# A change to a kernel

A Trainium2 kernel in Tile. Each change is traced through the code before it is run; then its result is given, and at the end why.

## The inputs

The reference program's inputs, by name, type and shape:

~~~text
x: float32 [6250, 256]
src: int32 [100000]
dst: int32 [100000]
L0_gnn_W: float32 [256, 256]
L0_mix_w_qkv: float32 [768, 256, 5]
L0_mix_bn_gamma: float32 [768]
L0_mix_bn_beta: float32 [768]
L0_mix_w_dw: float32 [768, 1, 5]
L0_mix_w_pw: float32 [768, 32, 1]
L0_mix_w_res: float32 [256, 512, 1]
L0_mix_b_res: float32 [256]
L0_ffn_W_gat: float32 [256, 16]
L0_ffn_att_src: float32 [4, 4]
L0_ffn_att_dst: float32 [4, 4]
L0_ffn_b_gat: float32 [16]
L0_ffn_ln_gamma: float32 [16]
L0_ffn_ln_beta: float32 [16]
L0_ffn_W1: float32 [4, 256, 512]
L0_ffn_b1: float32 [4, 512]
L0_ffn_W2: float32 [4, 512, 256]
L0_ffn_b2: float32 [4, 256]
L0_ffn_edge_index: int32 [2, 131072]
L1_gnn_W: float32 [2, 256, 256]
L1_gnn_b: float32 [2, 256]
L1_gnn_resW: float32 [256, 256]
L1_gnn_resb: float32 [256]
L1_mix_w_qkv: float32 [1536, 256]
L1_mix_w_out: float32 [256, 512]
L1_mix_b_out: float32 [256]
L1_ffn_gamma: float32 [256]
L1_ffn_beta: float32 [256]
L1_ffn_Wr: float32 [256, 8]
L1_ffn_br: float32 [8]
L1_ffn_W1: float32 [8, 256, 512]
L1_ffn_b1: float32 [8, 512]
L1_ffn_W2: float32 [8, 512, 256]
L1_ffn_b2: float32 [8, 256]
~~~

## The kernel

This version passes the check below. Parts that the changes do not touch are left out, as marked.

~~~python
import math
from contextlib import ExitStack, nullcontext
from types import SimpleNamespace
import concourse.bass as bass
import concourse.tile as tile
from concourse import mybir
from concourse._compat import with_exitstack
F32 = mybir.dt.float32
F32R = mybir.dt.float32r
BF16 = mybir.dt.bfloat16
I32 = mybir.dt.int32
U16 = mybir.dt.uint16
AF = mybir.ActivationFunctionType
ALU = mybir.AluOpType
AX = mybir.AxisListType
# ... lines 16 to 18 left out
PSUM = bass.MemoryType.PSUM
DRAM = bass.MemoryType.DRAM
P = 128
N = 6250
D = 256
NG = 49
NPAD = NG * P
LAST = N - (NG - 1) * P
NB = NG + 1
# ... lines 28 to 30 left out
ATANH_MAX = 0.5 * math.log((1.0 + MAXN32) / (1.0 - MAXN32))
# ... lines 32 to 38 stand in the diff
def chunks(total, size):
    return [(i, min(size, total - i)) for i in range(0, total, size)]
class Env:
    def __init__(self, ctx, tc):
        self.ctx, self.tc, self.nc = ctx, tc, tc.nc
        self.cp = ctx.enter_context(tc.tile_pool(name="consts", bufs=1))
        self.big = ctx.enter_context(tc.tile_pool(name="big", bufs=1))
        self.sp = ctx.enter_context(tc.tile_pool(name="small", bufs=2))
        self.dp = ctx.enter_context(tc.tile_pool(name="dram", bufs=1, space=DRAM))
        nc, cp = self.nc, self.cp
        self.iota = cp.tile([P, P], F32, name="iota")
        nc.gpsimd.iota(self.iota, pattern=[[1, P]], base=0, channel_multiplier=0,
                       allow_small_or_imprecise_dtypes=True)
        part = cp.tile([P, 1], F32, name="part")
        nc.gpsimd.iota(part, pattern=[[0, 1]], base=0, channel_multiplier=1,
                       allow_small_or_imprecise_dtypes=True)
        self.part = part
        self.ident = cp.tile([P, P], F32, name="ident")
        nc.vector.tensor_scalar(self.ident, self.iota, part, None, op0=ALU.is_equal)
        self.step = cp.tile([P, P], F32, name="step")
        nc.vector.tensor_scalar(self.step, self.iota, -1.0, part, op0=ALU.add, op1=ALU.is_equal)
        nc.vector.tensor_tensor(self.step, self.ident, self.step, op=ALU.subtract)
        nc.vector.tensor_scalar(self.step[:, :1], part, P - 1.0, None, op0=ALU.is_equal)
        nc.vector.tensor_scalar(self.step[:1, :1], self.step[:1, :1], 1.0, None, op0=ALU.add)
        nc.vector.tensor_scalar(self.step, self.step, 0.5, None, op0=ALU.mult)
# ... lines 64 to 66 left out
        nc.vector.tensor_scalar(self.valid, part, float(LAST), None, op0=ALU.is_lt)
# ... lines 68 to 79 left out
        shape = list(like.shape)
# ... lines 81 to 97 left out
        self.tc.keep_in_program_order(self.nc.scalar.preload_act_table_set("natural_log_exp_and_others"))
# ... lines 99 to 106 stand in the diff
        nc = self.nc
        ps = pp.tile([P, 4, P], F32, tag=tag, bufs=2, name="tp")[:, :2]
# ... lines 109 to 133 left out
class Bitonic:
    def __init__(self, e, X, pp, F, streams):
        self.e, self.nc, self.X, self.pp, self.F, self.streams = e, e.nc, X, pp, F, streams
        self.cur = {s: 0 for s in streams}
        self.levels = (F * P - 1).bit_length()
        self.hold = {}
# ... lines 140 to 145 left out
        self.cur[s] = 1 - c
# ... lines 147 to 160 left out
        c, F = k - 7, self.F
# ... lines 162 to 170 left out
        for b0, n in chunks(s[1] - s[0], 4):
            ps = self.pp.tile([P, 512], F32, tag="srt", bufs=2, name="srt_ps")
# ... lines 173 to 180 left out
        self.hold[s] = r
# ... lines 182 to 185 left out
        for ps, b0, n in self.hold[s]:
# ... lines 187 to 193 left out
        D, nb = d // P, self.F // P
        at = {b0 + i: ps[:, i * P : (i + 1) * P] for s in self.streams for ps, b0, n in self.hold[s] for i in range(n)}
# ... lines 196 to 203 left out
    def wide(self, d):
        for s in self.streams:
            a, o = self.swap(s)
        F = self.F
        at = F // (2 * d) * 2 * d
# ... lines 209 to 212 left out
        if at < F:
            m = max(0, F - at - d)
            if m:
# ... lines 216 to 222 stand in the diff
            w += [lambda k=k, c=c, s=s: self.stage(s, 1 << c, k) for k in range(1, 7) for c in range(k - 1, -1, -1)]
            w += stages(s, 6) + [lambda s=s: self.turn(s, 8)]
        for k in range(8, self.levels + 1):
            top = k - 8
# ... lines 227 to 244 stand in the diff
        self.T = self.C + NG * run
        assert self.C % max(run, 1) == 0
        self.F = -(-self.T // P) * P
        nb = self.F // P
        self.streams = [(0, (nb + 1) // 2), ((nb + 1) // 2, nb)]
    def space(self, wp):
        self.X = [wp.tile([P, self.F], F32, name=f"{self.name}_X{i}") for i in range(2)]
    def load_edges(self, t, ap, fill, most):
        nc, C = self.e.nc, self.C
# ... lines 254 to 261 left out
    def prepare(self, wp, key_ap, other_ap, n_act=0):
        e, C, nc = self.e, self.C, self.e.nc
        X = self.X
# ... lines 265 to 280 left out
        nc, C = self.e.nc, self.C
        n_act = n_act // 8 * 8 if n_act < C else C
# ... lines 283 to 286 left out
    def count(self, wp, pp, deg, n_act=0):
        e, C, nc = self.e, self.C, self.e.nc
        n_act = n_act // 8 * 8 if n_act < C else C
        ps = [pp.tile([P, NG], F32, tag="srt", bufs=2, name=f"deg_ps{i}") if m else None
              for i, m in enumerate((n_act, C - n_act))]
# ... lines 292 to 297 left out
            og = wp.tile([P, NG, 8], BF16, tag="og", bufs=2, name="og")
# ... lines 299 to 304 left out
                        ol = wp.tile([P, 4, P], BF16, tag="ola", bufs=2, name="ol")
# ... lines 306 to 308 left out
                ol = wp.tile([P, P, 8], BF16, tag="s_t", bufs=2, name="ol")
# ... lines 310 to 320 left out
                d = pp.tile([P, NG], F32, tag="srt", bufs=2, name="runs_ps")
# ... lines 322 to 329 left out
        at = len(more) / (len(w) + 1)
        mixed, j = [], 0
# ... lines 332 to 343 left out
    def pads(self, wp, pp, deg):
        e, C, T, F, nc = self.e, self.C, self.T, self.F, self.e.nc
        X = self.X[0].bitcast(I32)
        ps = pp.tile([P, NG], F32, tag="srt", bufs=2, name="cnt_ps")
        nc.tensor.matmul(ps, e.ones, deg, start=True, stop=True)
        need_i = wp.tile([P, NG], I32, tag="need_i", name="need_i")
        nc.vector.tensor_scalar(need_i, ps, -1.0, None, op0=ALU.mult)
# ... lines 351 to 356 stand in the diff
            nc.vector.tensor_scalar(at, e.iota[:, :NG], 256.0, -256.0 * NG, op0=ALU.mult, op1=ALU.add)
            nc.vector.tensor_tensor(at, at, need[:, 1], op=ALU.mult)
# ... lines 359 to 366 left out
        nc, C = self.e.nc, self.C
# ... lines 368 to 372 left out
    def mark(self):
        X = self.X[0].bitcast(I32)
# ... lines 375 to 381 stand in the diff
        w += [(lambda i=i: count[i](), 2.0) for i in range(-(-self.C // 8) + 1)]
        if self.run:
            return w + [lambda: self.pads(wp, pp, deg)] + self.sort(pp) + [lambda: self.finish(wp)]
# ... lines 385 to 398 stand in the diff
        self.gidx, self.dl = K, other[:, :T]
        self.gts = wp.tile([1, T], I32, tag=f"{self.name}_lg", name=f"{self.name}_gts")
        nc.vector.tensor_scalar(self.gts, K[:1], 21, 63, op0=ALU.logical_shift_right, op1=ALU.bitwise_and)
        nc.vector.tensor_scalar(dl, K, 13, 255, op0=ALU.logical_shift_right, op1=ALU.bitwise_and)
        nc.vector.tensor_copy(self.dl, dl)
        nc.vector.tensor_scalar(K, K, 8191, None, op0=ALU.bitwise_and)
    def save_rows(self):
        X = self.X[self.net.cur[self.streams[0]]].bitcast(I32)
# ... lines 407 to 412 stand in the diff
            self.gts[0:1, t : t + n], engines=list(engines), min_val=0, max_val=NG,
            skip_runtime_bounds_check_because="groups are below 49, or 49 for tiles that are none")
# ... lines 415 to 421 left out
class Tiles:
    run = 1
    def __init__(self, e, wp, kept, kept_g, name, t0, T):
        self.e, self.T = e, T
        t = wp.tile([P, 2, T], F32, name=f"{name}_kept")
        e.nc.sync.dma_start(t, kept[:, :, t0 : t0 + T])
        self.gidx, self.dl = t[:, 0].bitcast(I32), t[:, 1]
        self.gts = wp.tile([1, T], I32, name=f"{name}_gts")
        e.nc.sync.dma_start(self.gts, kept_g[:, t0 : t0 + T])
# ... lines 431 to 437 stand in the diff
    def __init__(self, e, name, n_edges):
        super().__init__(e, name, n_edges)
        self.bins = NG - self.LOW, NG * self.LOW
        self.T = self.C + self.bins[0]
        self.F = -(-(self.C + sum(self.bins)) // P) * P
        self.low0 = self.F - self.C - self.bins[1]
        self.trash = ((self.bins[0] << 21) | (128 << 13) | N)
        cp, dp = e.cp, e.dp
# ... lines 446 to 449 left out
        self.kept_l = dp.tile([P, 2, self.F - self.low0], BF16, name=f"{name}_kept_l")
        self.kept_s = dp.tile([P, self.F - self.low0], F32, name=f"{name}_kept_s")
    def temp(self, wp, shape, dt=I32):
        return wp.tile(shape, dt, tag="s_t", bufs=2, name="s_t")
    def prepare(self, wp, key_ap, other_ap, n_act=0):
        nc, C = self.e.nc, self.C
        key, code = (self.X[i].bitcast(I32)[:, :C] for i in (1, 0))
        t0, t1 = (self.temp(wp, [P, self.F - self.low0])[:, :C] for _ in range(2))
# ... lines 458 to 463 left out
        nc.vector.scalar_tensor_tensor(code, key, 2.0, t0, op0=ALU.mult, op1=ALU.subtract)
# ... lines 465 to 469 left out
        nc.vector.tensor_scalar(t1, oth, 7, None, op0=ALU.arith_shift_right)
# ... lines 471 to 476 left out
        nc.vector.tensor_tensor(t1, t1, code, op=ALU.bitwise_xor)
        nc.vector.tensor_tensor(t1, t1, t0, op=ALU.bitwise_and)
        nc.vector.tensor_tensor(code, code, t1, op=ALU.bitwise_xor)
    def begin_pairs(self, pp):
        self.pairs_ps = pp.tile([self.LOW, NG], F32, tag="srt", bufs=2, name="pairs_ps")
        self.counted = 0
    def end_pairs(self, wp):
        self.pairs = wp.tile([self.LOW, NG], F32, name="pairs")
        self.e.nc.vector.tensor_copy(self.pairs, self.pairs_ps)
    def count_pairs(self, wp, iota8, og, c0, n):
        nc, C = self.e.nc, self.C
        o = wp.tile([P, NG, 8], BF16, tag="og2", bufs=2, name="og2")
# ... lines 489 to 494 left out
    def pads(self, wp, pp, deg):
        e, C, F, nc, L = self.e, self.C, self.F, self.e.nc, self.LOW
        H, B = self.bins[0], sum(self.bins)
        ps = pp.tile([P, 512], F32, tag="srt", bufs=2, name="cnt_ps")
        nc.tensor.matmul(ps[:, :NG], e.ones, deg, start=True, stop=True)
        ps2 = pp.tile([P, 512], F32, tag="srt", bufs=2, name="cnt2_ps")
        for g in range(L):
            sel = wp.tile([L, P], F32, tag="og2", bufs=2, name="pairs_sel")
# ... lines 503 to 505 left out
        ni = wp.tile([P, B], I32, tag="ola", bufs=2, name="bins_i")
# ... lines 507 to 527 left out
        for b0, w in chunks(self.bins[1], P):
# ... lines 529 to 531 left out
        X = self.X[0].bitcast(I32)
# ... lines 533 to 540 left out
        nc, T, low = self.e.nc, self.T, slice(self.low0, self.F)
        K, o = K.bitcast(I32), other.bitcast(I32)
        t0, t1 = (self.temp(wp, [P, self.F - self.low0]) for _ in range(2))
        nc.vector.tensor_scalar(o[:, low], K[:, low], 15, 4095, op0=ALU.logical_shift_right, op1=ALU.bitwise_and)
        same = t1.bitcast(F32)
# ... lines 546 to 554 left out
        K, o, dl = K[:, :T], o[:, :T], other[:, :T]
        nc.vector.tensor_scalar(o, K, 21, 63, op0=ALU.logical_shift_right, op1=ALU.bitwise_and)
        gts = wp.tile([1, T], I32, tag=f"{self.name}_lg", name=f"{self.name}_gts")
# ... lines 558 to 561 left out
        nc.vector.tensor_scalar(K, K, 8191, None, op0=ALU.bitwise_and)
        nc.vector.tensor_scalar(K, K, float(N), None, op0=ALU.min)
# ... lines 564 to 567 left out
        self.main = Tiles(self.e, wp, self.kept, self.kept_g, f"{self.name}_m", 0, self.HIGH_TILES)
    def rest(self, wp):
        return Tiles(self.e, wp, self.kept, self.kept_g, f"{self.name}_r", self.HIGH_TILES, self.T - self.HIGH_TILES)
    def more(self, i):
        return self.e.nc.values_load(self.n_tiles[:, i : i + 1], min_val=0, max_val=self.F,
                                     skip_runtime_bounds_check_because="the sort has as many tiles")
class Pairs:
    def __init__(self, srt):
        self.e, self.srt = srt.e, srt
        self.blocks = srt.e.dp.tile([(srt.F + 1) * P, P], F32, name="pair_blocks")
    def clear(self, wp):
        z = wp.tile([P, P], F32, name="pair_z")
        self.e.nc.vector.memset(z, 0.0)
# ... lines 581 to 607 stand in the diff
                nc.vector.scalar_tensor_tensor(o[:, i], prev[0], same[:, t + i : t + i + 1], s.ps[:, i],
# ... lines 609 to 616 left out
    def sums(self, wp, pp, tag, table, acc):
# ... lines 618 to 634 left out
        def end():
            for k in range(2):
# ... lines 637 to 639 left out
                for i in range(L):
# ... lines 641 to 647 stand in the diff
        self.work = [w if isinstance(w, tuple) else (w, 1.0) for w in work]
        self.per = sum(w for _, w in self.work) / max(steps, 1)
        self.goal = self.done = 0.0
        self.at = 0
    def step(self):
        self.goal += self.per
        while self.at < len(self.work) and self.done + self.work[self.at][1] / 2 <= self.goal + 1e-6:
            f, w = self.work[self.at]
            with self.tc.high_priority(offset=self.ahead) if self.ahead else nullcontext():
                f()
            self.done += w
            self.at += 1
    def finish(self):
        while self.at < len(self.work):
# ... lines 662 to 670 stand in the diff
    for t in range(srt.T):
        with e.tc.high_priority(offset=ahead):
# ... lines 673 to 700 left out
def layernorm_terms(e, name):
    mv = e.cp.tile([P, NG, 2], F32, tag="ln_mv", name=f"{name}_mv")
    rs = e.cp.tile([P, NG], F32, tag="ln_rs", name=f"{name}_rs")
    nb = e.cp.tile([P, NG], F32, tag="ln_nb", name=f"{name}_nb")
    return mv, rs, nb
def layernorm_finish(e, mv, rs, nb):
    e.rsqrt(rs, mv[:, :, 1], bias=EPS)
    e.nc.vector.scalar_tensor_tensor(nb, mv[:, :, 0], -1.0, rs, op0=ALU.mult, op1=ALU.mult)
# ... lines 709 to 920 left out
    def finish(self, c4):
        e, nc = self.e, self.e.nc
        rn = self.wp.tile([P, NG], F32, name="m_rn")
        e.rsqrt(rn, self.ss, floor=1e-30)
        nc.vector.tensor_tensor(c4, self.ss, rn, op=ALU.mult)
        nc.scalar.activation(c4, c4, AF.Tanh)
        nc.vector.tensor_scalar(c4, c4, MAXN, None, op0=ALU.min)
        nc.vector.tensor_tensor(c4, c4, rn, op=ALU.mult)
def layer0_first(e, a, srts, router, pairs):
# ... lines 930 to 936 left out
    table = e.dp.tile([NPAD, D], F32, name="table0")
    mv, rs, nb = layernorm_terms(e, "ln0")
    with e.tc.tile_pool(name="p0", bufs=1) as wp, e.tc.tile_pool(name="p0_ps", bufs=1, space=PSUM) as pp:
        e.signs = Signs(e, wp)
        f = wp.tile([P, NG], F32, name="log_f")
        tscale = wp.tile([P, NG], F32, name="tscale")
        s_src.space(wp)
# ... lines 944 to 950 stand in the diff
                load_nodes(e, acc[:, g0 : g0 + n], a["x"], g0, n)
# ... lines 952 to 957 stand in the diff
            ss = w0.tile([P, NG], F32, name="xn_ss")
            nc.vector.tensor_tensor(ss, rs, rs, op=ALU.mult)
            nc.vector.scalar_tensor_tensor(ss, mv[:, :, 1], float(D), ss, op0=ALU.mult, op1=ALU.mult)
# ... lines 961 to 969 stand in the diff
            nc.vector.reciprocal(f, f)
            nc.vector.tensor_tensor(tscale, deg_s, f, op=ALU.mult)
            e.log_table()
            net = Interleave(s_src.sort(pp), 4 * NG)
            for g in range(NG):
                nc.scalar.activation(acc[:, g], acc[:, g], AF.Identity, bias=nb[:, g : g + 1], scale=rs[:, g : g + 1])
                e.transpose2(hT[:, g], acc[:, g], pp, tag="agg")
                net.step()
# ... lines 978 to 987 stand in the diff
            net.finish()
            s_src.finish(wp)
# ... lines 990 to 1005 stand in the diff
# ... lines 1006 to 1031 left out
class Router:
    CH = 80
    def __init__(self, e, srt):
        self.e, self.srt = e, srt
        self.slots = srt.F * P
        assert srt.n == self.slots
        dram = lambda shape, name: e.dp.tile(shape, F32, name=name)
        self.table = dram([NPAD, 20], "gat_table")
        self.target = dram([NPAD, 4], "gat_target")
        self.at_first = dram([self.slots + NPAD, 4], "gat_first")
        self.sums = dram([self.slots + 1, 24], "gat_sums")
        self.carried = dram([NPAD + 2 * P, 24], "gat_carried")
        self.writes = []
        self.first_i = e.cp.tile([P, NG], I32, name="gat_first_i")
        self.last_i = e.cp.tile([P, NG], I32, name="gat_last_i")
        self.used = e.cp.tile([1, 1], I32, name="gat_used")
    def clear(self, wp):
        nc = self.e.nc
        z = wp.tile([P, 512], F32, name="gat_z")
        nc.vector.memset(z, 0.0)
# ... lines 1052 to 1059 stand in the diff
        v = self.carried[:].rearrange("(p r) c -> p r c", p=P)
        nc.sync.dma_start(v, none[:, None, :].to_broadcast(list(v.shape)))
# ... lines 1062 to 1314 left out
class Experts:
# ... lines 1316 to 1328 left out
    def run(self, xs, yT, gates, g0, n):
# ... lines 1330 to 1340 left out
        for x in range(E + 1):
# ... lines 1342 to 1351 left out
            if prev is not None:
                for j in range(n):
                    ps = pp.tile([P, 512], F32, tag="o", bufs=3, name="o_ps")
                    for hb in range(4):
                        nc.tensor.matmul(ps[:, :D], prev[:, hb, j * P : (j + 1) * P], self.w2[:, 4 * (x - 1) + hb],
                                         start=(hb == 0), stop=(hb == 3))
# ... lines 1358 to 1369 stand in the diff
        nc = e.nc
        self.out = e.dp.tile([NPAD, 4 * D], F32, name="f0_out")
        self.b1 = wp.tile([P, 16], F32, name="f0_b1")
        nc.sync.dma_start(self.b1, a["f0_b1"])
        self.b2 = wp.tile([P, 4, D], F32, name="f0_b2")
        nc.sync.dma_start(self.b2, row_bc(a["f0_b2"].rearrange("x d -> (x d)"), 4 * D))
    def work(self):
        w, old = [], None
        for x in range(4):
            w.append((lambda x=x: self.weights(x), 0.0))
            for g0, n in chunks(NG, 2):
                s = SimpleNamespace(x=x, g0=g0, n=n)
                for hb in range(4):
                    w.append((lambda s=s, hb=hb: self.hidden(s, hb), n))
                    if old is not None and hb % 2 and hb // 2 < old.n:
                        w.append((lambda s=old, j=hb // 2: self.result(s, j), 2.0))
                old = s
        return w + [(lambda s=old, j=j: self.result(s, j), 2.0) for j in range(old.n)]
# ... lines 1388 to 1404 left out
    def result(self, s, j):
        nc = self.e.nc
        ps = self.pp.tile([P, D], F32, tag="o", bufs=2, name="f0_o")
        for hb in range(4):
            nc.tensor.matmul(ps, s.hid[:, hb, j * P : (j + 1) * P], s.w2[:, hb], start=(hb == 0), stop=(hb == 3))
# ... lines 1410 to 1421 stand in the diff
    inv_d = e.cp.tile([P, NG], F32, name="inv_d")
    gates = e.cp.tile([P, NG, 4], F32, name="gates0")
    mv, rs, nb = layernorm_terms(e, "ln1")
    yT = acc[:, :NG].rearrange("p g (k n) -> p g k n", k=2)
    wp = ctx.enter_context(e.tc.tile_pool(name="p2", bufs=1))
    with e.tc.tile_pool(name="p2a", bufs=1) as w0, e.tc.tile_pool(name="p2_ps", bufs=1, space=PSUM) as pp:
        router.weights(wp, a)
        ex = Experts0(e, w0, pp, yT, a)
        before = e.tc.tile_pool(name="p2p", bufs=1)
        w1 = before.__enter__()
# ... lines 1432 to 1434 left out
        for g0, n in chunks(NG, 7):
            gs = slice(g0, g0 + n)
# ... lines 1437 to 1443 stand in the diff
                y = w1.tile([P, D], F32, tag="y", bufs=2, name="y")
                normalize(e, y, xs, g, rs, nb)
# ... lines 1446 to 1467 left out
    wp1 = ctx.enter_context(e.tc.tile_pool(name="l1", bufs=1, reuse_waits="tile"))
    pp1 = ctx.enter_context(e.tc.tile_pool(name="l1_ps", bufs=1, space=PSUM))
# ... lines 1470 to 1473 left out
    with e.tc.tile_pool(name="p2t", bufs=1) as w0:
# ... lines 1475 to 1480 left out
        with e.tc.tile_pool(name="p2d", bufs=1, reuse_waits="tile") as w1, e.tc.tile_pool(name="p2d_ps", bufs=1, space=PSUM) as pp:
# ... lines 1482 to 1527 left out
class Conv1:
    def __init__(self, e, wp, pp, a, acc, xs, deg, inv):
        self.e, self.wp, self.pp, self.acc, self.xs, self.deg, self.inv = e, wp, pp, acc, xs, deg, inv
        self.tables = [e.dp.tile([NPAD, D], F32, name=f"table1_{l}") for l in range(2)]
        self.kept = e.dp.tile([NPAD, D], F32, name="kept")
        self.xT = xs.rearrange("p g (k n) -> p g k n", k=2)
        self.kept_xT = e.dp.tile([P, NG * D], F32, name="kept_xT")
        self.w = wp.tile([P, 3, 2, D], F32, name="g1_w")
        e.nc.sync.dma_start(self.w, a["g1_W"].rearrange("(t k p) o -> p t k o", p=P, k=2))
# ... lines 1537 to 1540 left out
    def first(self, g, x):
# ... lines 1542 to 1546 left out
        nc.scalar.activation(self.acc[:, g], ps, AF.Copy, scale=self.deg[:, g : g + 1])
        self.write(0, g)
# ... lines 1549 to 1558 stand in the diff
        self.deg2 = wp.tile([P, NG], F32, name="g1_deg2")
        nc.vector.tensor_tensor(self.deg2, self.deg, self.deg, op=ALU.mult)
# ... lines 1561 to 1569 left out
    def product(self, xT, w, bias):
        nc = self.e.nc
        ps = self.pp.tile([P, D], F32, tag="mm", bufs=2, name="g1_ps")
        for k in range(2):
            nc.tensor.matmul(ps, xT[:, k], w[:, k], start=(k == 0), stop=False)
        r = slice(32 * bias, 32 * bias + 1)
        nc.tensor.matmul(ps, self.e.ones[r], self.bias[r], start=False, stop=True)
        return ps
    def residual(self, l, g):
        nc = self.e.nc
        if l == 0:
            ps = self.product(self.xT[:, g], self.w[:, 2], 0)
            nc.vector.scalar_tensor_tensor(self.acc[:, g], ps, self.inv[:, g : g + 1], self.acc[:, g],
                                           op0=ALU.mult, op1=ALU.add)
        else:
            xT = self.wp.tile([P, 2, P], F32, tag="g1_xT", bufs=2, name="g1_xT")
            self.e.transpose2(xT, self.xs[:, g], self.pp)
            nc.scalar.activation(self.xs[:, g], self.product(xT, self.w[:, 2], 1), AF.Copy)
    def result(self, g):
        e, nc = self.e, self.e.nc
        x = self.wp.tile([P, D], F32, tag="rows", bufs=12, name="g1_x")
        nc.sync.dma_start(x, by_group(self.kept, g, 1)[:, 0])
        xT = self.wp.tile([P, 2, P], F32, tag="g1_xT", bufs=2, name="g1_xT")
        e.transpose2(xT, self.acc[:, g], self.pp)
        ps = self.pp.tile([P, D], F32, tag="mm", bufs=2, name="g1_ps")
        for k in range(2):
            nc.tensor.matmul(ps, xT[:, k], self.w[:, 1, k], start=(k == 0), stop=(k == 1))
# ... lines 1597 to 1605 stand in the diff
        m = wp.tile([P, 2, 16], F32, name="a_wm")
        nc.vector.tensor_reduce(m, self.wkv, axis=AX.X, op=ALU.add)
        nc.vector.tensor_scalar(m, m, 1.0 / 64, None, op0=ALU.mult)
# ... lines 1609 to 1617 stand in the diff
        wp, nc = self.wp, self.e.nc
# ... lines 1619 to 1627 stand in the diff
        for h in range(8):
# ... lines 1629 to 1631 left out
    def normalize(self, s):
        e, nc, st = self.e, self.e.nc, s.st
# ... lines 1634 to 1645 left out
    def matrix(self):
# ... lines 1647 to 1661 left out
        for k in range(2):
            ps = pp.tile([P, 512], F32, tag="kv", bufs=2, name="a_G_ps")
# ... lines 1664 to 1676 stand in the diff
    E = 8
    T = -(-2 * N // P) + 8
    TRASH = NPAD
    def __init__(self, e, wp, a):
        self.e, self.wp, self.a = e, wp, a
        nc, E = e.nc, self.E
        self.w1 = e.dp.tile([E * P, 1028], F32, name="f1_w1")
# ... lines 1684 to 1870 left out
def layer1_first(ctx, e, a, s_dst, conv):
    nc, acc = e.nc, conv.acc
    accf = acc.rearrange("p g d -> p (g d)")
    with ExitStack() as inner:
        wp = inner.enter_context(e.tc.tile_pool(name="l1a", bufs=1, reuse_waits="tile"))
        conv.biases(wp, a)
        conv.wp = wp
        pairs = conv.pairs
        many = s_dst.more(0)
        with e.tc.tile_pool(name="l1r", bufs=1) as w2:
            with e.tc.If(many > s_dst.HIGH_TILES):
                aggregate(e, s_dst.rest(w2), w2, conv.pp, conv.tables[0], accf, bufs=6)
            low = slice(s_dst.low0, s_dst.F - s_dst.LOW_TILES)
# ... lines 1884 to 1910 stand in the diff
            mv, rs, nb = layernorm_terms(e, "ln3")
            e.log_table()
            y = acc[:, :NG]
            def sums(gs):
                for g in range(gs.start, gs.stop):
                    conv.result(g)
                    e.stats(mv[:, g], conv.xs[:, g])
                for g0 in range(gs.start, gs.stop, 4):
                    n = min(4, gs.stop - g0)
                    nc.sync.dma_start(by_group(ex.out, g0, n), conv.xs[:, g0 : g0 + n])
# ... lines 1921 to 1945 left out
def layer1_second(e, ex, out):
    with e.tc.tile_pool(name="l2_ps", bufs=1, space=PSUM) as pp:
        with e.tc.tile_pool(name="l2a", bufs=1, reuse_waits="tile") as wp:
            ex.places(wp, pp)
        with e.tc.tile_pool(name="l2b", bufs=1, reuse_waits="tile") as wp:
# ... lines 1951 to 2009 left out
~~~

## The check

Each version is built for the chip and then run in the instruction-level simulator with its race detector on. The run must end, and the outputs must be finite and agree with the reference within bounds. A version can fail by a data race, a semaphore race, a deadlock, NaN or inf, wrong values, a read of memory that it has not written, or a refusal by the build. The simulator fills memory that was never written with NaN and refuses most reads of bytes that still belong to an earlier tile. Tile gives a tile its slot at its first write; tiles of one tag take their slots in the order in which the code first writes them, while other ready work may be reordered; a deadlock over slots is found when the kernel is built.

## Change 1, to the kernel above

~~~diff
--- before.py
+++ after.py
@@ -32,7 +32,7 @@
 FAR = -1e30
 REGS = 16
 SIGN = -0x80000000
-MAIN = 800
+MAIN = 788
 MARK = 0x20000000
 def row_bc(ap, n):
     return bass.AP(tensor=ap.tensor, offset=ap.offset, ap=[[0, P], [1, n]])
@@ -99,8 +99,8 @@
     def clip_factor(self, out, ss):
         self.rsqrt(out, ss, floor=1e-18, log=True)
         self.nc.vector.tensor_scalar(out, out, ATANH_MAX, 1.0, op0=ALU.mult, op1=ALU.min)
-    def stats(self, mv, x):
-        st = self.sp.tile([P, 6], F32, tag="bn6", bufs=4, name="bn6")
+    def stats(self, mv, x, many=False):
+        st = self.sp.tile([P, 6], F32, tag="bn6s" if many else "bn6", bufs=16 if many else 4, name="bn6")
         self.nc.vector.bn_stats(st, x)
         self.nc.vector.bn_aggr(mv, st)
     def transpose2(self, out, x, pp, tag="tp", dve=False):
@@ -216,7 +216,7 @@
                 self.minmax(a[:, at : at + m], a[:, at + d : at + d + m], o[:, at : at + m], o[:, at + d : at + d + m])
             end = min(F, at + d)
             self.nc.scalar.activation(o[:, at + m : end], a[:, at + m : end], AF.Copy)
-    def work(self):
+    def work(self, run=0):
         w, S = [], self.streams
         stages = lambda s, top: [lambda c=c: self.stage(s, 1 << c) for c in range(top, -1, -1)]
         for s in S:
@@ -227,18 +227,27 @@
             if top > 6:
                 w.append(lambda top=top: self.first_wide(1 << top))
                 w += [lambda c=c: self.wide(1 << c) for c in range(top - 1, 6, -1)]
+            end = run.bit_length() - 1 if run and k == self.levels else 0
             for s in S:
                 if top > 6:
-                    w += stages(s, 6)
+                    w += stages(s, 6)[: 7 - end]
                 else:
                     w += [lambda s=s, top=top: self.first(s, 1 << top)] + stages(s, top - 1)
+                if run and k == self.levels:
+                    continue
                 w.append(lambda s=s: self.turn(s))
+            if run and k == self.levels:
+                break
             for s in S:
                 w += [lambda s=s: self.first(s, 64)] + stages(s, 5)
                 w.append(lambda s=s, k=k: self.turn(s, k + 1 if k < self.levels else None))
         return w
+ACTN = 60
+ACT0 = 32
+EARLY1 = 80
+EARLY4 = 30
 class Sorted:
-    PARTS = 2
+    MAIN = 848
     def __init__(self, e, name, n_edges, run=1):
         self.e, self.name, self.n, self.run = e, name, n_edges, run
         self.C = (n_edges + P - 1) // P
@@ -351,6 +360,11 @@
         nc.vector.tensor_scalar(need_i, need_i, self.run * P - 1, None, op0=ALU.bitwise_and)
         need = wp.tile([P, 2, NG], F32, tag="need", name="need")
         nc.vector.tensor_copy(need[:, 0], need_i)
+        n = wp.tile([P, 1], F32, tag="tiles_n", name="tiles_n")
+        nc.vector.tensor_tensor(need[:, 1], need[:, 0], ps, op=ALU.add)
+        nc.vector.tensor_reduce(n, need[:, 1], axis=AX.X, op=ALU.add)
+        self.used = e.cp.tile([1, 1], I32, name=f"{self.name}_used")
+        nc.vector.tensor_scalar(self.used, n[:1], 1.0 / P, None, op0=ALU.mult)
         for r in range(self.run):
             nc.vector.tensor_scalar(need[:, 1], need[:, 0], -float(r * P), e.part, op0=ALU.add, op1=ALU.is_gt)
             at = wp.tile([P, NG], F32, tag="pad_at", name="pad_at")
@@ -375,7 +389,7 @@
         self.e.nc.vector.tensor_tensor(X, X, self.e.signs.mark.to_broadcast([P, self.F]), op=ALU.bitwise_or)
     def all_work(self, wp, pp, key_ap, other_ap, deg):
         self.streams = [(0, self.F // P)]
-        n_act = self.C // self.PARTS
+        n_act = self.C if self.run else self.C * ACTN // 100
         w = [(lambda: None, 30.0), lambda: self.prepare(wp, key_ap, other_ap, n_act)]
         count = []
         w.append(lambda: count.extend(self.count(wp, pp, deg, n_act)))
@@ -385,14 +399,10 @@
         return w + [self.mark] + self.sort(pp) + [self.save_rows]
     def sort(self, pp):
         self.net = Bitonic(self.e, self.X, pp, self.F, self.streams)
-        return self.net.work()
+        return self.net.work(self.run)
     def finish(self, wp):
-        nc, T = self.e.nc, self.T
-        K = self.X[self.net.cur[self.streams[0]] ^ 1]
-        for s in self.streams:
-            for ps, b0, n in self.net.hold[s]:
-                nc.scalar.activation(K[:, b0 * P : (b0 + n) * P], ps[:, : n * P], AF.Copy)
-        self.decode(wp, K, self.X[self.net.cur[self.streams[0]]])
+        c = self.net.cur[self.streams[0]]
+        self.decode(wp, self.X[c], self.X[1 - c])
     def decode(self, wp, K, other):
         nc, T = self.e.nc, self.T
         K, dl = K.bitcast(I32)[:, :T], other.bitcast(I32)[:, :T]
@@ -407,6 +417,14 @@
         self.rows = self.e.dp.tile([1, 1 + self.F * P + 1024], I32, name=f"{self.name}_rows")
         o = self.rows[0, 1 : 1 + self.F * P]
         self.e.nc.sync.dma_start(o.rearrange("(b q j) -> q b j", q=P, j=P), X.rearrange("q (b j) -> q b j", j=P))
+    def many(self):
+        return self.e.nc.values_load(self.used, min_val=0, max_val=self.F,
+                                     skip_runtime_bounds_check_because="the sort has as many tiles")
+    def part(self, t0, t1):
+        p = Tiles.__new__(Tiles)
+        p.e, p.T, p.run = self.e, t1 - t0, self.run
+        p.gidx, p.dl, p.gts = self.gidx[:, t0:t1], self.dl[:, t0:t1], self.gts[:, t0:t1]
+        return p
     def groups(self, t, engines=(DVE,)):
         n = min(REGS, self.T - t)
         _, regs = self.e.nc.values_load_multi_w_load_instructions(
@@ -431,7 +449,6 @@
     groups = Sorted.groups
 class Halves(Sorted):
     LOW = 4
-    PARTS = 1
     HIGH_TILES = 592
     LOW_TILES = 320
     FIRST = 48
@@ -581,27 +598,29 @@
         self.e.nc.sync.dma_start(self.blocks[self.srt.F * P :], z)
     def begin(self, wp):
         nc, e = self.e.nc, self.e
-        self.iota = wp.tile([P, P], BF16, name="pair_iota")
-        nc.vector.tensor_copy(self.iota, e.iota)
+        self.iota = wp.tile([P, P, 8], BF16, name="pair_iota")
+        nc.vector.tensor_copy(self.iota, e.iota[:, :, None].to_broadcast([P, P, 8]))
         self.so_far = wp.tile([P, P], F32, name="pair_so_far")
         nc.vector.memset(self.so_far, 0.0)
     def build(self, wp, pp, tag, t0, T, keep):
         nc, srt = self.e.nc, self.srt
-        lanes = wp.tile([P, 2, T], F32, name=f"pair_l{t0}")
+        lanes = wp.tile([P, 2, T], BF16, name=f"pair_l{t0}")
         same = wp.tile([P, T], F32, name=f"pair_s{t0}")
         c = slice(t0 - srt.low0, t0 - srt.low0 + T)
-        nc.gpsimd.dma_start(lanes, srt.kept_l[:, :, c])
+        nc.sync.dma_start(lanes, srt.kept_l[:, :, c])
         nc.sync.dma_start(same, srt.kept_s[:, c])
-        prev = [self.so_far]
+        prev, one = [self.so_far], [None]
         def first(s, t, n):
-            one = wp.tile([P, 2, 4, P], BF16, tag="pair_one", bufs=2, name="pair_one")
-            for i in range(2):
-                for j in range(n):
-                    nc.vector.tensor_scalar(one[:, i, j], self.iota, lanes[:, i, t + j : t + j + 1], None,
-                                            op0=ALU.is_equal)
+            if t % 8 == 0:
+                one[0] = wp.tile([P, 2, P, 8], BF16, tag="pair_one", bufs=2, name="pair_one")
+                m = min(8, T - t)
+                for i in range(2):
+                    nc.vector.tensor_tensor(one[0][:, i, :, :m], self.iota[:, :, :m],
+                                            lanes[:, i, None, t : t + m].to_broadcast([P, P, m]), op=ALU.is_equal)
             s.ps = pp.tile([P, 4, P], F32, tag=tag, bufs=2, name="pair_ps")
             for i in range(n):
-                nc.tensor.matmul(s.ps[:, i], one[:, 0, i], one[:, 1, i], start=True, stop=True)
+                nc.tensor.matmul(s.ps[:, i], one[0][:, 0, :, t % 8 + i], one[0][:, 1, :, t % 8 + i],
+                                 start=True, stop=True)
         def second(s, t, n):
             o = wp.tile([P, 4, P], F32, tag="pair_o", bufs=3, name="pair_o")
             for i in range(n):
@@ -641,7 +660,7 @@
                     nc.tensor.transpose(ps[:, i], o[:, i], self.e.ident)
                 v = acc[:, :L, k * P : (k + 1) * P]
                 nc.vector.tensor_tensor(v, v, ps, op=ALU.add)
-        return [(lambda g=g: step(g), 1.7) for g in range(NG)] + [(end, 1.0)]
+        return [(lambda g=g: step(g), 2.6) for g in range(NG)] + [(end, 2.0)]
 class Interleave:
     def __init__(self, work, steps, tc=None, ahead=0):
         self.tc, self.ahead = tc, ahead
@@ -662,9 +681,9 @@
             with self.tc.high_priority(offset=self.ahead) if self.ahead else nullcontext():
                 self.work[self.at][0]()
             self.at += 1
-def aggregate(e, srt, wp, pp, table, acc, works=(), bufs=8, ahead=1500, lag=0):
+def aggregate(e, srt, wp, pp, table, acc, works=(), bufs=8, ahead=1500, lag=0, early=0):
     nc = e.nc
-    il = [Interleave(list(w), srt.T, e.tc, first) for w, first in works]
+    il = [Interleave(list(w), srt.T - early, e.tc, first) for w, first in works]
     split = table.shape[1] == 2 * D
     dt = F32R if split else F32
     regs, done = None, []
@@ -944,7 +963,7 @@
         s_gat.space(wp)
         mix = Mix0(e, wp, pp, hT, a)
         with e.tc.tile_pool(name="p0a", bufs=1) as w0:
-            s_src.prepare(w0, a["src"], a["dst"], s_src.C * 28 // 100)
+            s_src.prepare(w0, a["src"], a["dst"], s_src.C * ACT0 // 100)
             router.clear(w0)
             pairs.clear(w0)
             for g0, n in chunks(NG, 4):
@@ -952,6 +971,9 @@
             nc.vector.memset(acc[:, NG], 0.0)
             w0T = w0.tile([P, 2, D], F32, name="w0")
             nc.sync.dma_start(w0T, a["g0_WT"].rearrange("(k p) o -> p k o", p=P))
+            for w in s_src.count(w0, pp, deg_s, s_src.C * ACT0 // 100):
+                w()
+            s_src.pads(w0, pp, deg_s)
             for g in range(NG):
                 e.stats(mv[:, g], acc[:, g])
             layernorm_finish(e, mv, rs, nb)
@@ -961,9 +983,6 @@
             logmap_factor(e, w0, f, ss)
             nc.vector.tensor_tensor(rs, rs, f, op=ALU.mult)
             nc.vector.tensor_tensor(nb, nb, f, op=ALU.mult)
-            for w in s_src.count(w0, pp, deg_s, s_src.C * 28 // 100):
-                w()
-            s_src.pads(w0, pp, deg_s)
             nc.vector.tensor_scalar(deg_s, deg_s, 1.0, None, op0=ALU.add)
             e.rsqrt(deg_s, deg_s)
             nc.vector.tensor_scalar(f, f, 0.25, None, op0=ALU.max)
@@ -978,10 +997,10 @@
             mix.batchnorm(acc, w0, net.step)
             for g in range(NG):
                 net.step()
-                ps = pp.tile([P, 512], F32, tag="mm", bufs=1, name="t0_ps")
+                ps = pp.tile([P, D], F32, tag="x", bufs=2, name="t0_ps")
                 for k in range(2):
-                    nc.tensor.matmul(ps[:, :D], hT[:, g, k], w0T[:, k], start=(k == 0), stop=(k == 1))
-                nc.scalar.activation(acc[:, g], ps[:, :D], AF.Copy, scale=tscale[:, g : g + 1])
+                    nc.tensor.matmul(ps, hT[:, g, k], w0T[:, k], start=(k == 0), stop=(k == 1))
+                nc.scalar.activation(acc[:, g], ps, AF.Copy, scale=tscale[:, g : g + 1])
                 if g % 4 == 3 or g == NG - 1:
                     g0, n = g // 4 * 4, g % 4 + 1
                     nc.sync.dma_start(by_group(table, g0, n), acc[:, g0 : g0 + n])
@@ -990,16 +1009,19 @@
         with e.tc.tile_pool(name="p1", bufs=1, reuse_waits="tile") as w1:
             mix.wp = w1
             gat = s_gat.all_work(w1, pp, a["edges"][1], a["edges"][0], deg_g) + [lambda: router.places(w1, pp, deg_g)]
-            aggregate(e, s_src, w1, pp, table, acc.rearrange("p g d -> p (g d)"),
-                      ((gat, 400), (mix.work(), 0)), bufs=6)
-            mix.finish(c4)
             ft = hT.rearrange("p g k n -> p g (k n)")
-            for g0, n in chunks(NG, 4):
+            def residual(g0, n):
                 x = w1.tile([P, 4, D], F32, tag="m_vv", bufs=2, name="x_in")
                 load_nodes(e, x[:, :n], a["x"], g0, n)
                 for j in range(n):
                     nc.vector.scalar_tensor_tensor(ft[:, g0 + j], ft[:, g0 + j], c4[:, g0 + j : g0 + j + 1], x[:, j],
                                                    op0=ALU.mult, op1=ALU.add)
+            mixed = mix.work() + [(lambda: mix.finish(c4), 0.5)]
+            mixed += [(lambda c=c: residual(*c), 1.0) for c in chunks(NG, 4)]
+            accf = acc.rearrange("p g d -> p (g d)")
+            with e.tc.If(s_src.many() > s_src.MAIN):
+                aggregate(e, s_src.part(s_src.MAIN, s_src.T), w1, pp, table, accf, bufs=6)
+            aggregate(e, s_src.part(0, s_src.MAIN), w1, pp, table, accf, ((gat, 400), (mixed, 0)), bufs=6, early=EARLY1)
     return ft, acc, deg_s
 def normalize(e, out, xs, g, rs, nb):
     e.nc.scalar.activation(out, xs[:, g], AF.Identity, bias=nb[:, g : g + 1], scale=rs[:, g : g + 1])
@@ -1052,8 +1074,8 @@
         v = self.at_first[: self.slots].rearrange("(p a r) c -> p a (r c)", p=P, r=P)
         for i in range(v.shape[1]):
             nc.sync.dma_start(v[:, i], z)
-        v = self.sums[P * MAIN : self.slots].rearrange("(p a r) c -> p a (r c)", p=P, r=16)
-        nc.sync.dma_start(v, z[:, None, : 16 * 24].to_broadcast(list(v.shape)))
+        v = self.sums[P * MAIN : self.slots].rearrange("(p a r) c -> p a (r c)", p=P, r=4)
+        nc.sync.dma_start(v, z[:, None, : 4 * 24].to_broadcast(list(v.shape)))
         none = wp.tile([P, 24], F32, name="gat_none")
         nc.vector.memset(none, 0.0)
         nc.vector.memset(none[:, :4], FAR)
@@ -1358,12 +1380,6 @@
                     nc.vector.scalar_tensor_tensor(xs[:, g0 + j], ps[:, :D], gates[:, j, x - 1 : x], xs[:, g0 + j],
                                                    op0=ALU.mult, op1=ALU.add)
             prev = hid
-def layer_stats(e, xs, name):
-    mv, rs, nb = layernorm_terms(e, name)
-    for g in range(NG):
-        e.stats(mv[:, g], xs[:, g])
-    layernorm_finish(e, mv, rs, nb)
-    return rs, nb
 class Experts0:
     def __init__(self, e, wp, pp, yT, a):
         self.e, self.wp, self.pp, self.yT, self.a = e, wp, pp, yT, a
@@ -1410,12 +1426,6 @@
         nc.vector.tensor_tensor(s.y[:, j], ps, self.b2[:, s.x], op=ALU.add)
         if j == s.n - 1:
             nc.sync.dma_start(by_group(self.out, s.g0, s.n)[:, :, s.x * D : (s.x + 1) * D], s.y[:, : s.n])
-def layer_stats(e, xs, name):
-    mv, rs, nb = layernorm_terms(e, name)
-    for g in range(NG):
-        e.stats(mv[:, g], xs[:, g])
-    layernorm_finish(e, mv, rs, nb)
-    return rs, nb
 def layer0_second(ctx, e, a, xs, acc, deg_s, router, s_dst, pairs):
     nc = e.nc
     deg_d = e.cp.tile([P, NG], F32, name="deg_d")
@@ -1437,7 +1447,7 @@
             for g in range(g0, g0 + n):
                 nc.vector.scalar_tensor_tensor(xs[:, g], acc[:, g], deg_s[:, g : g + 1], xs[:, g],
                                                op0=ALU.mult, op1=ALU.add)
-                e.stats(mv[:, g], xs[:, g])
+                e.stats(mv[:, g], xs[:, g], many=True)
             e.rsqrt(rs[:, gs], mv[:, gs, 1], bias=EPS, log=True)
             nc.vector.scalar_tensor_tensor(nb[:, gs], mv[:, gs, 0], -1.0, rs[:, gs], op0=ALU.mult, op1=ALU.mult)
             for g in range(g0, g0 + n):
@@ -1549,10 +1559,16 @@
     def keep(self, g0, n):
         self.e.nc.sync.dma_start(self.kept_xT[:, g0 * D : (g0 + n) * D].rearrange("p (g d) -> p g d", d=D),
                                  self.xs[:, g0 : g0 + n])
+    def again(self, wp, g):
+        xT = wp.tile([P, 2, P], F32, tag="a_xT", bufs=3, name="a_xT")
+        self.e.nc.sync.dma_start(xT.rearrange("p k n -> p (k n)"), self.kept_xT[:, g * D : (g + 1) * D])
+        return xT
     def second(self, g):
         nc, acc = self.e.nc, self.acc
-        nc.vector.tensor_scalar(self.xs[:, g], acc[:, g], self.deg[:, g : g + 1], 0.0, op0=ALU.mult, op1=ALU.max)
-        nc.scalar.activation(acc[:, g], acc[:, g], AF.Relu, scale=self.deg2[:, g : g + 1])
+        if g % 5 < 2:
+            nc.scalar.activation(acc[:, g], acc[:, g], AF.Relu, scale=self.deg2[:, g : g + 1])
+        else:
+            nc.vector.tensor_scalar(acc[:, g], acc[:, g], self.deg2[:, g : g + 1], 0.0, op0=ALU.mult, op1=ALU.max)
         self.write(1, g)
     def biases(self, wp, a):
         nc = self.e.nc
@@ -1597,9 +1613,10 @@
         nc.vector.scalar_tensor_tensor(self.xs[:, g], ps, self.deg[:, g : g + 1], self.xs[:, g],
                                        op0=ALU.mult, op1=ALU.add)
         nc.vector.scalar_tensor_tensor(self.xs[:, g], self.xs[:, g], 0.0, x, op0=ALU.max, op1=ALU.add)
+ATT = 36
 class Attend1:
-    def __init__(self, e, wp, keep, pp, conv, a):
-        self.e, self.wp, self.pp, self.conv, self.a = e, wp, pp, conv, a
+    def __init__(self, e, wp, conv, a):
+        self.e, self.wp, self.conv, self.a = e, wp, conv, a
         nc = e.nc
         self.wkv = wp.tile([P, 2, 16, 64], F32, tag="a_wkv", name="a_wkv")
         nc.sync.dma_start(self.wkv.rearrange("p k h d -> p k (h d)"), a["a_wkvT"].rearrange("(k p) o -> p k o", p=P))
@@ -1609,9 +1626,10 @@
         nc.vector.tensor_tensor(self.wkv, self.wkv, m[:, :, :, None].to_broadcast([P, 2, 16, 64]), op=ALU.subtract)
         self.dots = wp.tile([P, 4, P], F32, name="a_dots")
         nc.vector.memset(self.dots, 0.0)
-        self.G = keep.tile([P, 2, D], F32, name="a_G")
-    def work(self):
-        s = [SimpleNamespace(g=g) for g in range(NG)]
+        self.G = wp.tile([P, 2, D], F32, name="a_G")
+    def work(self, pp, groups, again=False):
+        self.pp = pp
+        s = [SimpleNamespace(g=g, again=again) for g in groups]
         stages = (lambda s: self.features(s, 0), lambda s: self.features(s, 1), self.normalize, self.products)
         return staged([tuple(lambda s=s, f=f: f(s) for f in stages) for s in s], (2.2, 2.2, 1.0, 1.2))
     def features(self, s, j):
@@ -1619,9 +1637,10 @@
         if j == 0:
             s.kv = wp.tile([P, 2, 512], F32, tag="a_kv", bufs=3, name="a_kv")
             s.st = wp.tile([P, 3, 16], F32, tag="a_st", bufs=3, name="a_st")
+            s.xT = self.conv.again(wp, s.g) if s.again else self.conv.xT[:, s.g]
         ps = self.pp.tile([P, 512], F32, tag="kv", bufs=2, name="a_ps")
         for k in range(2):
-            nc.tensor.matmul(ps, self.conv.xT[:, s.g, k],
+            nc.tensor.matmul(ps, s.xT[:, k],
                              self.wkv[:, k, 8 * j : 8 * j + 8].rearrange("p h d -> p (h d)"),
                              start=(k == 0), stop=(k == 1))
         nc.scalar.activation(s.kv[:, j], ps, AF.Copy)
@@ -1664,13 +1683,11 @@
             for i in range(4):
                 nc.tensor.matmul(ps[:, :D], wq[:, i, k * P : (k + 1) * P], m1[:, i], start=(i == 0), stop=(i == 3))
             nc.vector.tensor_copy(self.G[:, k], ps[:, :D])
-    def result(self, wp, g):
-        conv, nc = self.conv, self.e.nc
+    def result(self, g):
+        conv, nc, wp = self.conv, self.e.nc, self.wp
         x = wp.tile([P, D], F32, tag="a_x", bufs=3, name="a_x")
         nc.sync.dma_start(x, by_group(conv.kept, g, 1)[:, 0])
-        xT = wp.tile([P, 2, P], F32, tag="a_xT", bufs=3, name="a_xT")
-        nc.sync.dma_start(xT.rearrange("p k n -> p (k n)"), conv.kept_xT[:, g * D : (g + 1) * D])
-        ps = conv.product(xT, self.G, 2)
+        ps = conv.product(conv.again(wp, g), self.G, 2)
         nc.vector.tensor_tensor(x, x, ps, op=ALU.add)
         nc.sync.dma_start(by_group(conv.kept, g, 1)[:, 0], x)
 class Experts1:
@@ -1884,27 +1901,32 @@
             with e.tc.If(s_dst.more(1) > s_dst.LOW_TILES):
                 for f, _ in pairs.build(w2, conv.pp, "tp", low.start, low.stop - low.start, True):
                     f()
+        mid = ExitStack()
+        att = Attend1(e, mid.enter_context(e.tc.tile_pool(name="att", bufs=1, reuse_waits="tile")), conv, a)
         with e.tc.tile_pool(name="l1b", bufs=1) as w2, e.tc.tile_pool(name="l1b_ps", bufs=1, space=PSUM) as p2:
-            att = Attend1(e, w2, wp, p2, conv, a)
             e.log_table()
             work = blend(pairs.build(w2, conv.pp, "tp", low.stop, s_dst.LOW_TILES, False),
-                         att.work(),
+                         att.work(p2, range(ATT)),
                          [(lambda g=g: conv.residual(0, g), 1.3) for g in range(NG)],
                          [(lambda c=c: conv.keep(*c), 0.0) for c in chunks(NG, 7)])
-            work += pairs.sums(w2, conv.pp, "tp", conv.tables[0], acc) + [(att.matrix, 6.0)]
+            work += pairs.sums(w2, conv.pp, "tp", conv.tables[0], acc)
             aggregate(e, s_dst.main, wp, conv.pp, conv.tables[0], accf, ((work, 0),), bufs=12, lag=6)
         for g in range(NG):
             conv.second(g)
+        for g in range(NG):
+            nc.vector.tensor_scalar(conv.xs[:, g], acc[:, g], conv.inv[:, g : g + 1], None, op0=ALU.mult)
         ex = Experts1(e, ctx.enter_context(e.tc.tile_pool(name="f1", bufs=1, side="right", reuse_waits="tile")), a)
         with e.tc.tile_pool(name="l1q", bufs=1) as w2:
             with e.tc.If(many > s_dst.HIGH_TILES):
                 aggregate(e, s_dst.rest(w2), w2, conv.pp, conv.tables[1], accf, bufs=6)
         with e.tc.tile_pool(name="l1d", bufs=1) as w2, e.tc.tile_pool(name="l1d_ps", bufs=1, space=PSUM) as p2:
-            work = pairs.sums(w2, p2, "kv", conv.tables[1], acc)
-            work += [(lambda g=g: att.result(w2, g), 1.3) for g in range(NG)]
+            work = att.work(p2, range(ATT, NG), True) + [(att.matrix, 6.0)]
+            work += pairs.sums(w2, p2, "kv", conv.tables[1], acc)
+            work += [(lambda g=g: att.result(g), 1.3) for g in range(NG)]
             work += [(lambda g=g: conv.residual(1, g), 1.7) for g in range(NG)] + [lambda: ex.router(w2, p2)]
             work += [(lambda x=x: ex.weights(w2, p2, x), 1.0) for x in range(ex.E)]
-            aggregate(e, s_dst.main, wp, conv.pp, conv.tables[1], accf, ((work, 0),), bufs=12, lag=6)
+            aggregate(e, s_dst.main, wp, conv.pp, conv.tables[1], accf, ((work, 0),), bufs=12, lag=6, early=EARLY4)
+        mid.close()
         ex.second_weights(ctx.enter_context(e.tc.tile_pool(name="f1w", bufs=1, side="right", reuse_waits="tile")))
         with (e.tc.tile_pool(name="l1e", bufs=1, reuse_waits="tile") as w2,
               e.tc.tile_pool(name="l1e_ps", bufs=1, space=PSUM) as p2):
~~~

### Trace

1. The diff in order.
 - Global `MAIN` 800 to 788; `stats` gains tag "bn6s" with 16 buffers.
 - `Bitonic.work(run)` ends the last level before its final turns; `ACTN`, `ACT0`, `EARLY*` and `Sorted.MAIN = 848` are new.
 - `Sorted.pads` computes `self.used`; `all_work` changes `n_act`; `finish` decodes `X[c]` with `X[1 - c]`; `many` and `part` are new.
 - `Pairs` uses an 8-wide one-hot in BF16; weights change; `aggregate` gains `early`.
 - Layer 0: `count` and `pads` move up, `t0_ps` takes tag "x", `p1` gets a conditional aggregate, and `mix.finish` and residual become work.
 - `Router.clear` uses r=4; both `layer_stats` are removed.
 - `Conv1.again` is new and `second` no longer writes `xs`; `Attend1` moves to pool "att" and splits its work at 36; `xs` is formed after `second`.

2. `clear`: does `(p a r)` divide? `assert srt.n == self.slots`, with `self.slots = srt.F * P` and F a multiple of 128. Per partition, F − 788 rows must divide by 4. F divides by 4 and 788 = 4·197. The old r=16 would fail, since 788 = 16·49 + 4. The source `z[:, None, : 4 * 24]` is 96 of 512 columns. The shapes agree.

3. `work(run)`: is the order good enough without the last turns? With run=1, `end = 1.bit_length() - 1 = 0`, so `stages(s, 6)[:7]` keeps distances 64 down to 1 over columns. After them each column holds its proper 128 ranks, unsorted over partitions. The cut part permutes only inside a column. `pads` makes every group a multiple of `run * P`, and the trash remainder is then also whole columns, so each column carries one group. `gts` from `K[:1]` is valid on any partition. Aggregation by one-hot does not need order inside the tile.

4. For `Halves`, bins are group or pair. `same` on the low columns is per partition, and every partition of a bin's column carries the same bin. Lines 546 to 554 are left out; the bin fields printed (`15, 4095`) do not depend on order inside the column.

5. `finish`: which buffer is current? `stage` swaps through `cur`, and the last call wrote `X[cur]`. Both streams run equal numbers of stages, so `cur[streams[0]]` serves both. Nothing still reads `hold` there. With run=0, `end` is 0 and neither the continue nor the break is taken, so the GAT sort with `save_rows` is as it was.

6. `self.used`: `need[:, 1] = need[:, 0] + ps` has one PSUM and one SBUF input, legal on VectorE. Groups sum to multiples of 128, and times 1/128 is an exact integer. The fp32 sums stay far below 2^24. The `for r` loop overwrites `need[:, 1]` only after the reduce reads it. `Halves.pads` overrides this and never calls `many()`; only `s_src.many()` is called, after `s_src.pads`. The written name is `self.used` on that same object.

7. `part(848, T)` and `part(0, 848)`: real tiles come first, trash group 49 last, so skipping t ≥ 848 is right when `used` ≤ 848. When it is larger, the conditional part adds to `acc` before the main part, and sums commute. `groups` uses `self.T - t` and sliced `gts`, which `part` sets. Whether T is at least 848 depends on the edge count and on `run`, and the call that passes them is left out. No printed line contradicts it.

8. `early=80`: the interleave has 768 steps and is stepped 848 times. `while self.at < len(self.work)` stops the surplus.

9. Work order in `p1`: could residual read `c4` or alter `hT` too soon? `mixed` lists all `mix.work()`, then `mix.finish(c4)`, then residual; `Interleave` keeps list order, and Tile tracks accesses to `hT` and `c4`. The tag "m_vv" with 2 buffers is still written first in list order, each residual tile being read in the same call.

10. Moved `count` and `pads`: `deg_s` is written by `count`, read by `pads`, and only then incremented. The stretch in between uses `rs`, `nb`, `f` and `ss`. `prepare` and `count` both receive `C * ACT0 // 100`, so their split agrees.

11. `t0_ps`: [P, 256] fp32 is 1 KiB, padded to a bank, 2 slots under "x". Whether "x" exists already in this pool is not printed, so a bank total cannot be formed.

12. Pairs: at t=0 a tile is made with m=8, matmuls take columns 0 to 3; at t=4, `t % 8 + i` is 4 to 7; at t=8 a new tile is made. For T=320 the last pair is 312 and 316, m=8. For a ragged T, m = T − t covers both calls. `lanes[:, i, None, t : t + m]` is [P,1,m], broadcast to [P,P,m]. Lane values up to 128 are exact in BF16. `kept_l` is BF16 and so is `lanes`, so the sync DMA casts nothing. The Trainium skill (DMA: Bandwidth & Descriptors) confines casts to GpSimd; the move to `nc.sync` is therefore legal.

13. Slots of "pair_one": two firsts share one tile, and the third to fourth use the other. Matmuls on a tile are issued in the same `first` calls, before the tile after next is first written. No cycle of waits appears.

14. `second`: is `xs` still right? Before: deg·relu(acc). Now `acc` = deg²·relu(acc), then `xs = acc * inv`. `residual(0)` adds `ps * inv` into an `acc` later scaled by deg, so `inv` is the reciprocal, giving deg·relu. The `xs` loop stands before the second-layer aggregates that alter `acc`.

15. Overwriting `xs` destroys `xT`, while attention groups 36 to 48 remain. They use `again`, reading `kept_xT`. `conv.keep` over `chunks(NG, 7)` writes all 49 groups in the first aggregate's work, before `second`. The layout `(g d)` matches `[:, g * D : (g + 1) * D]`. Groups 0 to 35 read `xT` in the first phase. Together all 49 are covered once.

16. `dots` is set to zero once in `__init__` and stays in pool "att" through both phases. `matrix` follows the second `att.work`, and `att.result` follows `matrix`, so `G` is written before it is read. "a_xT" has 3 slots; each tile spans the two features stages, about two groups in flight. That fits.

17. Pools: "att" opens after `l1r` closes, outlives `l1b`, `l1q`, `l1d`, and `mid.close()` comes after they leave, so the left stack nests. `f1` is on the right. Space: "att" holds wkv 8 KiB, kv 12, dots 2, G 2, x 3, xT 3 KiB and small tiles, now beside `f1`. Other tiles there are left out, so no total can be formed; PSUM tags of `products` likewise.

18. Removed `layer_stats`: printed code calls `layernorm_terms` directly. A caller in unprinted lines cannot be judged.

19. No printed line gives a fault. The riskiest new access is the attention read of groups 36 to 48 after `xs` is reused, closed by `conv.keep` and `again`. What remains is room in SBUF and PSUM with "att" longer-lived. The forecast is a pass, with a refusal by the build as the main alternative.

Verdict before the run: it passes the check (chance of passing: 73 in 100).

### Result

The version passed the check.

## Why change 1 passed

A near version deadlocked:

~~~text
DeadlockException: Deadlock detected!
Tile ol_21330 (needed by I-21331, InstTensorTensor from kernel.py::317) is waiting for a slot of tag 's_t' of pool 'p2b' (bufs=2); all of that tag's slots are held by ol_20957, ol_21164.
Tile deg_ps1_20807 (needed by I-20959, InstMatmult from kernel.py::302) is waiting for a slot of tag 'srt' of pool 'p2_ps' (bufs=2); all of that tag's slots are held by deg_ps0_20806, pairs_ps_20810.
Tile og_21203 (needed by I-21204, InstTensorTensor from kernel.py::306) is waiting for a slot of tag 'og' (without tag= or offset=, a tile's tag is its name) of pool 'p2b' (bufs=2); all of that tag's slots are held by og_20945, og_21152.
[cut]
~~~

From that version to this one (the hunks that bear on the fault; 11 others are left out):

~~~diff
--- before.py
+++ after.py
@@ -243,8 +243,10 @@
                 w.append(lambda s=s, k=k: self.turn(s, k + 1 if k < self.levels else None))
         return w
-ACTN = 70
-EARLY1 = 50
+ACTN = 60
+ACT0 = 32
+EARLY1 = 80
 EARLY4 = 30
 class Sorted:
+    MAIN = 848
     def __init__(self, e, name, n_edges, run=1):
         self.e, self.name, self.n, self.run = e, name, n_edges, run
@@ -383,5 +390,5 @@
     def all_work(self, wp, pp, key_ap, other_ap, deg):
         self.streams = [(0, self.F // P)]
-        n_act = self.C * ACTN // 100
+        n_act = self.C if self.run else self.C * ACTN // 100
         w = [(lambda: None, 30.0), lambda: self.prepare(wp, key_ap, other_ap, n_act)]
         count = []
~~~

The easiest place to break is the pair of PSUM slots of tag `srt` while the `Halves` sort is counted. `count` makes one tile per nonzero part: `for i, m in enumerate((n_act, C - n_act))`, both with `tag="srt", bufs=2`. `Halves.begin_pairs` makes `pairs_ps` under the same tag, and it stays live until `end_pairs` copies it out.

The near version used `n_act = self.C * ACTN // 100` with `ACTN = 70` for every sort that goes through `all_work`. The second part was then nonzero, so `deg_ps0`, `deg_ps1` and `pairs_ps` needed three slots. The message shows this: `deg_ps1_20807` waits for `srt`, held by `deg_ps0_20806` and `pairs_ps_20810`. The waits on `og` and `ol` are likely its result, since matmuls that must read held one-hots cannot proceed.

The passing line is `n_act = self.C if self.run else self.C * ACTN // 100`. A `Halves` sort aggregates tiles and inherits `run=1`, so `C - n_act` is 0, the second entry is `None`, and two tiles fill two slots. Before the change, `PARTS = 1` in `Halves` did the same through `self.C // self.PARTS`. A sort with `run=0` still splits, but `begin_pairs` belongs to `Halves`. The deciding rule comes from the code's `bufs=2` and the message.

On a chip. No chip run of this version is shown, and a pass in the simulator leaves that open.

The trace in hindsight. The forecast was right. The pass was reached without testing the decisive place: step 1 notes only that "`all_work` changes `n_act`" and does not name the removed `PARTS = 1`, and step 10 compares only the `ACT0` split of `s_src`. No step counts `deg_ps0`, `deg_ps1` and `pairs_ps` against the two `srt` slots.

Recounted and sound: 788 is 4·197, 848 − 80 is 768 steps, and attention covers groups 0 to 35 and 36 to 48, 49 in all. Step 14 inferred the meaning of `inv`, step 7 an unprinted T, and step 9 unprinted `m_vv` users. Steps 11 and 17 left bank and space totals open; the build that passed settles that they fit. It also settles step 18's doubt about a `layer_stats` caller.

To carry over. When a change replaces a per-class constant that sets how a count is split, recount the live tiles of the shared PSUM tag for each subclass, here whether `C - n_act` is zero while `pairs_ps` is also held.
